# A change to a kernel

A Trainium2 kernel in Tile for eight cores. Each change is traced through the code before it is run; then its result is given, and at the end why.

## The inputs

From the reference program:

~~~python
kernel_name = 'mk_vit_tower_cls_d1_tok_img1024_r4_31c033'
~~~

The reference program's inputs, by name, type and shape, before any split over the cores:

~~~text
x: bfloat16 [64, 3, 96, 96]
cls_tok: bfloat16 [1, 1, 256]
L0_tok_W: bfloat16 [256, 768]
L0_tok_b: bfloat16 [256]
L0_tok_pos_embd: bfloat16 [1, 36, 256]
L0_attn_Wq: bfloat16 [256, 256]
L0_attn_Wk: bfloat16 [256, 256]
L0_attn_Wv: bfloat16 [256, 256]
L0_attn_Wo: bfloat16 [256, 256]
L0_ffn_gate_w: bfloat16 [16, 256]
L0_ffn_gate_bias: bfloat16 [16]
L0_ffn_w1: bfloat16 [16, 128, 256]
L0_ffn_w2: bfloat16 [16, 256, 128]
L0_ffn_w3: bfloat16 [16, 128, 256]
L0_ffn_ws1: bfloat16 [128, 256]
L0_ffn_ws2: bfloat16 [256, 128]
L0_ffn_ws3: bfloat16 [128, 256]
~~~

## The kernel

This version passes the check below.

~~~python
from contextlib import ExitStack
from concourse import bass, mybir
from concourse.replica_groups import get_cc_xor_peer_info
BF = mybir.dt.bfloat16
F32 = mybir.dt.float32
ALU = mybir.AluOpType
ACTF = mybir.ActivationFunctionType
AX = mybir.AxisListType
ET = mybir.EngineType
TILES = [(0, 3), (3, 3), (6, 2)]
BIG = 1.0e30
def input_shard_spec():
    e = ("core_a", "core_b", "hbm")
    return {
        "x": (e, None, None, None),
        "L0_ffn_w1": (e, None, None),
        "L0_ffn_w2": (e, None, None),
        "L0_ffn_w3": (e, None, None),
    }
def kernel(tc, ins, outs):
    nc = tc.nc
    ins = {k: v[tuple(slice(None) for _ in v.shape)] for k, v in ins.items()}
    out = outs[0][:, :, :]
    x = ins["x"]
    PE, V, S, G = nc.tensor, nc.vector, nc.scalar, nc.gpsimd
    with ExitStack() as ctx:
        const = ctx.enter_context(tc.tile_pool(name="const", bufs=1))
        work = ctx.enter_context(tc.tile_pool(name="work", bufs=2))
        small = ctx.enter_context(tc.tile_pool(name="small", bufs=6))
        hpool = ctx.enter_context(tc.tile_pool(name="hp", bufs=17))
        dpool = ctx.enter_context(tc.tile_pool(name="dram", bufs=1, space=bass.MemoryType.DRAM))
        psh = ctx.enter_context(tc.psum_pool(name="psh", bufs=1))
        psb = ctx.enter_context(tc.psum_pool(name="psb", bufs=1))
        turns, order = [0], [0, 1, 2, 3, 4]
        def ps(shape, dt=F32, bank=None):
            if bank is None:
                bank = order[turns[0] % 5]
                turns[0] += 1
            return psb.tile(shape, dt, name=f"b{bank}", tag=f"b{bank}")
        def f32(t):
            names = "abcde"[:len(t.shape) - 1]
            return t.rearrange(f"p {' '.join(names)} -> p ({' '.join(names)})").bitcast(F32)
        xs = const.tile([96, 3, 768], BF, name="xs")
        xv = x.rearrange("b c h w -> (b c h w)").rearrange("(j p f) -> p j f", j=3, p=96)
        for j in range(3):
            nc.sync.dma_start(out=xs[:, j, :], in_=xv[:, j, :])
        W_sb = const.tile([128, 2, 768], BF, name="W_sb")
        Wt_ = ins["L0_tok_W"].rearrange("(a p) d -> p a d", p=128)
        for a in range(2):
            nc.sync.dma_start(out=W_sb[:, a], in_=Wt_[:, a])
        w13 = const.tile([128, 2, 2, 256], BF, name="w13")
        w2n = const.tile([128, 2, 2, 128], BF, name="w2n")
        nc.sync.dma_start(out=w13[:, 0], in_=ins["L0_ffn_w1"].rearrange("e i d -> i e d"))
        nc.sync.dma_start(out=w13[:, 1], in_=ins["L0_ffn_w3"].rearrange("e i d -> i e d"))
        nc.sync.dma_start(out=w2n[:], in_=ins["L0_ffn_w2"].rearrange("e (a p) i -> p e a i", p=128))
        wz = const.tile([128, 256], BF, name="wz")
        V.memset(wz[:], 0.0)
        zt = const.tile([128, 1], F32, name="zt")
        V.memset(zt[:], 0.0)
        posb = const.tile([128, 256], BF, name="posb")
        V.memset(posb[:], 0.0)
        nc.sync.dma_start(out=posb[0:1, :], in_=ins["cls_tok"][0])
        nc.sync.dma_start(out=posb[1:37, :], in_=ins["L0_tok_pos_embd"][0])
        nc.sync.dma_start(out=posb[37:38, :], in_=ins["L0_tok_b"].unsqueeze(0))
        Wq = const.tile([128, 2, 256], BF, name="Wq")
        Wk = const.tile([128, 2, 256], BF, name="Wk")
        Wv = const.tile([128, 2, 256], BF, name="Wv")
        Wo = const.tile([128, 2, 256], BF, name="Wo")
        for t, n in ((Wk, "Wk"), (Wq, "Wq"), (Wv, "Wv"), (Wo, "Wo")):
            nc.sync.dma_start(out=t[:], in_=ins["L0_attn_" + n].rearrange("(a p) d -> p a d", p=128))
        gw = const.tile([16, 256], BF, name="gw")
        nc.sync.dma_start(out=gw[:], in_=ins["L0_ffn_gate_w"])
        gbias = const.tile([128, 16], BF, name="gbias")
        nc.sync.dma_start(out=gbias[:], in_=ins["L0_ffn_gate_bias"].partition_broadcast(128))
        ws13 = const.tile([128, 2, 256], BF, name="ws13")
        ws2 = const.tile([128, 2, 128], BF, name="ws2")
        nc.sync.dma_start(out=ws13[:, 0], in_=ins["L0_ffn_ws1"])
        nc.sync.dma_start(out=ws13[:, 1], in_=ins["L0_ffn_ws3"])
        nc.sync.dma_start(out=ws2[:], in_=ins["L0_ffn_ws2"].rearrange("(a p) i -> p a i", p=128))
        ident = const.tile([128, 128], BF, name="ident")
        G.memset(f32(ident[:]), 0.0)
        G.affine_select(out=ident[:], in_=ident[:], compare_op=ALU.not_equal, fill=1.0,
                        base=0, pattern=[[-1, 128]], channel_multiplier=1)
        nident = const.tile([128, 128], BF, name="nident")
        G.memset(f32(nident[:]), 0.0)
        G.affine_select(out=nident[:], in_=nident[:], compare_op=ALU.not_equal, fill=-1.0,
                        base=0, pattern=[[-1, 128]], channel_multiplier=1)
        sel_t = const.tile([128, 296], BF, name="sel")
        G.memset(sel_t[:].bitcast(F32), 0.0)
        sel = sel_t[:].rearrange("p (b n) -> p b n", n=37)
        G.affine_select(out=sel, in_=sel, compare_op=ALU.not_equal, fill=1.0,
                        base=-37, pattern=[[0, 8], [0, 37]], channel_multiplier=1)
        G.memset(sel[:, :, 0:1], 0.0)
        for r in (0, 64):
            G.affine_select(out=sel, in_=sel, compare_op=ALU.not_equal, fill=1.0,
                            base=-r, pattern=[[0, 8], [-1, 37]], channel_multiplier=1)
        patchT = const.tile([128, 6, 8, 37], BF, name="patchT")
        G.memset(patchT[:, :, :, 0:1], 0.0)
        mhalf = const.tile([128, 1], F32, name="mhalf")
        G.memset(mhalf[:], -0.5)
        hm = const.tile([128, 8], F32, name="hm")
        G.memset(hm[:], 1.0)
        G.affine_select(out=hm[:], in_=hm[:], compare_op=ALU.is_ge, fill=0.0,
                        base=0, pattern=[[-16, 8]], channel_multiplier=1)
        G.affine_select(out=hm[:], in_=hm[:], compare_op=ALU.is_ge, fill=0.0,
                        base=15, pattern=[[16, 8]], channel_multiplier=-1)
        hm4 = const.tile([128, 4], F32, name="hm4")
        G.tensor_tensor(out=hm4[:], in0=hm[:, 0:4], in1=hm[:, 4:8], op=ALU.add)
        cmask = const.tile([128, 37], BF, name="cmask")
        G.memset(cmask[:], 0.0)
        for r in (0, 64):
            G.affine_select(out=cmask[r:r + 64], in_=cmask[r:r + 64], compare_op=ALU.is_ge, fill=-BIG,
                            base=0, pattern=[[-1, 37]], channel_multiplier=1)
        pexp = []
        for T in range(3):
            t = const.tile([111, 18, 37], BF, name=f"pexp{T}")
            G.memset(t[:, 16:18, :], 0.0)
            pexp.append(t)
        qz = const.tile([128, 2, 8 * 148], BF, name="qz")
        V.memset(qz[:], 0.0)
        ptz = [const.tile([111, 6, 462], BF, name=f"ptz{T}") for T in range(3)]
        for T in range(2):
            S.copy(out=f32(ptz[T][:]), in_=zt[:111].broadcast_to([111, 1386]))
        vexp_t = const.tile([111, 8 * 306], BF, name="vexp")
        vexp = vexp_t[:].rearrange("p (b r g d) -> p b r g d", b=8, r=3, g=6)
        vsb = const.tile([111, 3, 3, 6, 17], BF, name="vsb")
        vdram = dpool.tile([296, 3, 6, 17], BF, name="vdram")
        gb05 = const.tile([128, 16], F32, name="gb05")
        gs8 = const.tile([128, 3, 8], F32, name="gs8")
        ob = const.tile([128, 3, 256], BF, name="ob")
        oall = const.tile([128, 3, 7, 256], BF, name="oall")
        G.memset(f32(ptz[2][:]), 0.0)
        G.memset(vexp_t[:].bitcast(F32), 0.0)
        G.memset(vsb[:, :, :, 5, 0:16], 0.0)
        G.memset(vsb[:, :, :, :, 16], 1.0)
        G.memset(gs8[:], -BIG)
        def filler(n, rhs, K, bank=None):
            if n:
                fill = ps([128, 256], F32, bank)
                for _ in range(n):
                    PE.matmul(fill[:], lhsT=wz[:K, 0:128], rhs=rhs, start=True, stop=True, skip_group_check=True)
        filler(14, wz[:], 128)
        xsv = xs[:].rearrange("p j (ph wp pw) -> p j wp ph pw", ph=8, wp=6)
        xg = const.tile([96, 3, 6, 8, 16], BF, name="xg")
        for j in range(3):
            V.tensor_copy(out=xg[:, j], in_=xsv[:, j])
        pT4 = patchT[:].rearrange("p (c u) b n -> p c u b n", u=2)
        pTf = patchT[:].rearrange("p k b n -> p k (b n)")
        sel_f = sel_t[:]
        WT = const.tile([128, 6, 2, 128], BF, name="WT")
        WTf = WT[:].rearrange("p k a e -> p k (a e)")
        wmine = const.tile([128, 2, 6, 128], BF, name="wmine")
        h_ps = []
        with tc.manual_schedule(engines={ET.PE}):
            for wp in range(6):
                p = ps([128, 8, 3, 6, 2], BF)
                pf = p[:].rearrange("p b c h u -> p (b c h u)")
                for j in range(3):
                    PE.transpose(pf[:, j * 96:(j + 1) * 96],
                                 xg[:, j, wp].rearrange("p a b -> p (a b)"), ident[0:96, 0:96])
                for u in range(2):
                    dst = pT4[:, :, u, :, 1 + wp:37:6]
                    src = p[:, :, :, :, u].rearrange("p b c h -> p c b h")
                    if u == 0 and wp % 3 < 2:
                        V.tensor_copy(out=dst, in_=src)
                    else:
                        S.copy(out=dst, in_=src)
            for k0 in (0, 3):
                p = psh.tile([128, 3, 2, 128], BF, name=f"w{k0}", tag=f"h{k0 // 3}")
                for k in range(3):
                    for a in range(2):
                        PE.transpose(p[:, k, a, :], W_sb[:, a, (k0 + k) * 128:(k0 + k + 1) * 128], ident[:])
                V.tensor_copy(out=WT[:, k0:k0 + 3], in_=p[:])
            for e in range(2):
                if e == 0:
                    p = psh.tile([128, 6, 128], BF, name="wm", tag="h2")
                else:
                    p = ps([128, 6, 128], BF)
                for m in range(2):
                    for a in range(2):
                        PE.transpose(p[:, 2 * m + a], w13[:, m, e, a * 128:(a + 1) * 128], ident[:])
                for a in range(2):
                    PE.transpose(p[:, 4 + a], w2n[:, e, a, :], ident[:])
                S.copy(out=wmine[:, e], in_=p[:])
            for T in range(3):
                h_ps.append(psh.tile([128, 256], F32, name=f"h{T}", tag=f"h{T}"))
            for T, (b0, ni) in enumerate(TILES):
                P, t0 = ni * 37, b0 * 37
                for k in range(6):
                    PE.matmul(h_ps[T][:P, :], lhsT=pTf[:, k, t0:t0 + P], rhs=WTf[:, k, :], start=(k == 0), stop=False)
                PE.matmul(h_ps[T][:P, :], lhsT=sel_f[:, t0:t0 + P], rhs=posb[:], start=False, stop=True)
            filler(8, WT[:, 0].rearrange("p a e -> p (a e)"), 128)
        walls = [const.tile([128, 8, 768], BF, name=f"wall{e}") for e in range(2)]
        def broadcast(e):
            with tc.collective(replica_groups=[list(range(8))], shared_outs=[walls[e][:]], sems=1) as cc:
                inc = cc.remote_dma_broadcast_einops(walls[e][:], wmine[:, e].rearrange("p s i -> p (s i)"),
                                                     remote_sem=cc.sems[0], repeat="R p f -> S p R f")
                cc.wait_inc(cc.sems[0], inc, acquire=[walls[e][:]])
        broadcast(0)
        xnT = const.tile([128, 2, 296], BF, name="xnT")
        x2T = const.tile([128, 2, 296], BF, name="x2T")
        kT = const.tile([128, 2, 296], BF, name="kT")
        kexp = const.tile([128, 2, 4, 296], BF, name="kexp")
        gT = const.tile([128, 2, 16], BF, name="gT")
        sts, mvs, rss, nbs, xns = {}, {}, {}, {}, {}
        sps, mxs, qps, os_, rcs, ons, oTs = {}, {}, {}, {}, {}, {}, {}
        def span(T):
            b0, ni = TILES[T]
            return b0, ni, ni * 37, b0 * 37
        def stats(T):
            stats_a(T)
            stats_b(T)
        def stats_a(T):
            P = span(T)[2]
            st = small.tile([128, 6], F32, name="st")
            V.bn_stats(out=st[:P], in_=h_ps[T][:P, :])
            sts[T] = st
        def stats_b(T):
            stats_c(T)
            stats_d(T)
        def stats_c(T):
            P, st = span(T)[2], sts[T]
            mv = small.tile([128, 2], F32, name="mv")
            V.bn_aggr(out=mv[:P], in_=st[:P])
            mvs[T] = mv
        def stats_d(T):
            P, mv = span(T)[2], mvs[T]
            rs = small.tile([128, 1], F32, name="rs")
            V.tensor_scalar(out=mv[:P, 1:2], in0=mv[:P, 1:2], scalar1=1e-5, scalar2=None, op0=ALU.add)
            G.tensor_tensor(out=rs[:P], in0=mv[:P, 1:2], in1=mhalf[:P], op=ALU.pow)
            rss[T] = rs
        def negmean(T):
            P = span(T)[2]
            nb = small.tile([128, 1], F32, name="nb")
            V.tensor_scalar(out=nb[:P], in0=mvs[T][:P, 0:1], scalar1=rss[T][:P], scalar2=-1.0, op0=ALU.mult, op1=ALU.mult)
            nbs[T] = nb
        def norm(T, act=False):
            P = span(T)[2]
            xn = work.tile([128, 256], BF, name="xn", bufs=3)
            if act:
                S.activation(out=xn[:P], in_=h_ps[T][:P, :], func=ACTF.Identity, scale=rss[T][:P], bias=nbs[T][:P])
            else:
                V.tensor_scalar(out=xn[:P], in0=h_ps[T][:P, :], scalar1=mvs[T][:P, 0:1], scalar2=rss[T][:P],
                                op0=ALU.subtract, op1=ALU.mult)
            xns[T] = xn
        def turn(T, dst, copy, bank):
            P, t0 = span(T)[2:]
            p = ps([128, 2, 112], BF, bank)
            for a in range(2):
                PE.transpose(p[:, a, :P], xns[T][:P, a * 128:(a + 1) * 128], ident[:P, :P])
            copy(out=dst[:, :, t0:t0 + P], in_=p[:, :, :P])
        def values(T, bank, copy):
            b0, ni, P, t0 = span(T)
            p = ps([128, 256], F32, bank)
            for a in range(2):
                PE.matmul(p[:P], lhsT=xnT[:, a, t0:t0 + P], rhs=Wv[:, a, :], start=(a == 0), stop=(a == 1))
            copy(out=vsb[:P, T, :, 0:5, 0:16], in_=p[:P, 0:240].rearrange("p (g r d) -> p r g d", r=3, d=16))
            copy(out=vsb[:P, T, 0, 5, 0:16], in_=p[:P, 240:256])
            nc.sync.dma_start(out=vdram[t0:t0 + P], in_=vsb[:P, T])
        def spread_values(lo, hi):
            for r in range(3):
                nc.sync.dma_start(out=vexp[r * 37:(r + 1) * 37, lo:hi, r].rearrange("k b g d -> k b (g d)"),
                                  in_=vdram[lo * 37:hi * 37, r].rearrange("(b k) g d -> k b (g d)", k=37))
        def projection(W, c, bank):
            p = ps([128, 296], F32, bank)
            for a in range(2):
                PE.matmul(p[:], lhsT=W[:, a, c * 128:(c + 1) * 128], rhs=xnT[:, a, :], start=(a == 0), stop=(a == 1))
            return p
        def mask_keys(c, ms):
            for m in ms:
                V.tensor_scalar(out=kexp[:, c, m, :], in0=kT[:, c, :], scalar1=hm4[:, m:m + 1], scalar2=None, op0=ALU.mult)
        def spread_queries(c):
            S.mul(out=qz[:, c].rearrange("p (b s) -> p b s", s=148)[:, :, :37],
                  in_=qps[c][:].rearrange("p (b t) -> p b t", t=37), mul=0.25)
        def scores(T, j, bank):
            b0, ni, P, t0 = span(T)
            s = ps([111, 2, 4, 37], F32, bank)
            PE.matmul(s[:P].rearrange("p c m k -> p (c m k)"), lhsT=sel_t[64 * j:64 * j + 64, t0:t0 + P],
                      rhs=cmask[64 * j:64 * j + 64].unsqueeze(1).broadcast_to([64, 8, 37]), start=True, stop=True)
            sps[T, j] = s
        def scores_of(T, j, c):
            b0, ni, P, t0 = span(T)
            for i in range(ni):
                b = b0 + i
                PE.matmul(sps[T, j][:P, c].rearrange("p m k -> p (m k)"),
                          lhsT=qz[64 * j:64 * j + 64, c, b * 148 - 37 * i:b * 148 - 37 * i + P],
                          rhs=kexp[64 * j:64 * j + 64, c, :, b * 37:(b + 1) * 37],
                          start=False, stop=True, skip_group_check=True)
        def maxima(T, j):
            P = span(T)[2]
            mx = small.tile([111, 8], BF, name="mx")
            V.tensor_reduce(out=mx[:P], in_=sps[T, j][:P].rearrange("p c m k -> p (c m) k"), axis=AX.X, op=ALU.max)
            mxs[T, j] = mx
        def shift(T, j):
            P = span(T)[2]
            PE.matmul(sps[T, j][:P].rearrange("p c m k -> p (c m k)"), lhsT=nident[:P, :P],
                      rhs=mxs[T, j][:P].unsqueeze(2).broadcast_to([P, 8, 37]), start=False, stop=True, skip_group_check=True)
        def exps(T, j):
            P = span(T)[2]
            S.activation(out=pexp[T][:P, 0:16].rearrange("p (c j m) k -> p c j m k", j=2, m=4)[:, :, j],
                         in_=sps[T, j][:P], func=ACTF.Exp)
        def probsT(T, bank, copies):
            P, ni = span(T)[2], span(T)[1]
            pef = pexp[T][:].rearrange("p h k -> p (h k)")
            pt = ps([111, 6, 112], BF, bank)
            for g in range(6):
                PE.transpose(pt[:, g, :P], pef[:P, g * 111:g * 111 + 111], ident[:P, :P])
            dst = ptz[T][:, :, :148 * ni].rearrange("p g (i s) -> p g i s", s=148)[:, :, :, :37]
            src = pt[:, :, 0:P].rearrange("p g (i t) -> p g i t", t=37)
            n = 6 // len(copies)
            for j, copy in enumerate(copies):
                copy(out=dst[:, j * n:(j + 1) * n], in_=src[:, j * n:(j + 1) * n])
        def attend(T, bank):
            b0, ni, P, t0 = span(T)
            o = ps([128, 18, 17], F32, bank)
            of = o[:].rearrange("p h d -> p (h d)")
            for g in range(6):
                for i in range(ni):
                    PE.matmul(of[:, g * 51:g * 51 + 51], lhsT=ptz[T][:, g, i * 111:i * 111 + 128],
                              rhs=vexp[:, b0 + i, :, g, :],
                              start=(i == 0), stop=(i == ni - 1))
            os_[T] = o
        def recip(T):
            P, o = span(T)[2], os_[T]
            rc = small.tile([111, 16], F32, name="rc")
            V.reciprocal(out=rc[:P], in_=o[:P, 0:16, 16])
            rcs[T] = rc
        def scale(T):
            P, o, rc = span(T)[2], os_[T], rcs[T]
            on = work.tile([111, 16, 16], BF, name="on", bufs=3)
            V.tensor_tensor(out=on[:P], in0=o[:P, 0:16, 0:16], in1=rc[:P].unsqueeze(2).broadcast_to([P, 16, 16]), op=ALU.mult)
            ons[T] = on
        def oturn(T, copy, bank):
            P = span(T)[2]
            onf = ons[T][:].rearrange("p h d -> p (h d)")
            p = ps([128, 2, 112], BF, bank)
            for a in range(2):
                PE.transpose(p[:, a, :P], onf[:P, a * 128:(a + 1) * 128], ident[:P, :P])
            oT = work.tile([128, 2, 111], BF, name="oT", bufs=3)
            copy(out=oT[:, :, :P], in_=p[:, :, :P])
            oTs[T] = oT
        def project(T):
            P = span(T)[2]
            for a in range(2):
                PE.matmul(h_ps[T][:P, :], lhsT=oTs[T][:, a, :P], rhs=Wo[:, a, :], start=False, stop=(a == 1), skip_group_check=True)
        wsT = const.tile([128, 6, 128], BF, name="wsT")
        def shared_weights(bank):
            p = ps([128, 6, 128], BF, bank)
            for s_ in range(6):
                m, a = divmod(s_, 2)
                PE.transpose(p[:, s_], ws13[:, m, a * 128:(a + 1) * 128] if m < 2 else ws2[:, a, :], ident[:])
            return p
        def gate_logits(T):
            P, t0 = span(T)[2:]
            for a in range(2):
                PE.matmul(lg[:P, T, :], lhsT=x2T[:, a, t0:t0 + P], rhs=gT[:, a, :], start=(a == 0), stop=(a == 1))
        Vc, Sc = V.tensor_copy, S.copy
        with tc.manual_schedule(engines={ET.PE, ET.Activation, ET.DVE, ET.Pool}):
            stats(0)
            stats(1)
            negmean(0)
            stats(2)
            norm(0, act=True)
            norm(1)
            turn(0, xnT, Sc, 0)
            G.tensor_scalar(out=gb05[:], in0=gbias[:], scalar1=0.5, scalar2=None, op0=ALU.add)
            filler(2, xns[0][:111, :], 111, 3)
            norm(2)
            turn(1, xnT, Sc, 1)
            values(0, 4, Vc)
            turn(2, xnT, Sc, 2)
            values(1, 3, Sc)
            kp = [projection(Wk, 0, 0)]
            S.copy(out=kT[:, 0, :], in_=kp[0][:])
            mask_keys(0, (0, 1, 2, 3))
            kp.append(projection(Wk, 1, 1))
            S.copy(out=kT[:, 1, :], in_=kp[1][:])
            mask_keys(1, (0, 1, 2))
            qps[0] = projection(Wq, 0, 2)
            spread_queries(0)
            S.activation(out=kexp[:, 1, 3, :], in_=kp[1][:], func=ACTF.Copy, scale=hm4[:, 3:4])
            qps[1] = projection(Wq, 1, 3)
            spread_queries(1)
            values(2, 4, Sc)
            spread_values(0, 6)
            spread_values(6, 8)
            scores(0, 0, 0)
            scores(0, 1, 2)
            scores_of(0, 0, 0)
            scores_of(0, 1, 0)
            scores(1, 0, 1)
            scores(1, 1, 3)
            scores_of(0, 0, 1)
            maxima(0, 0)
            scores_of(0, 1, 1)
            maxima(0, 1)
            for j in range(2):
                scores_of(1, j, 0)
                scores_of(1, j, 1)
                maxima(1, j)
            for j in range(2):
                shift(0, j)
                exps(0, j)
            for j in range(2):
                scores(2, j, (4, 0)[j])
                scores_of(2, j, 0)
                scores_of(2, j, 1)
                maxima(2, j)
            gate0 = small.tile([111, 1], BF, name="gate0")
            G.tensor_copy(out=gate0[:74], in_=mxs[2, 1][:74, 0:1])
            broadcast(1)
            for j in range(2):
                shift(1, j)
                exps(1, j)
            probsT(0, 2, (Vc,))
            for j in range(2):
                shift(2, j)
                exps(2, j)
            probsT(1, 1, (Vc,))
            tl = const.tile([1, 1], F32, name="tl")
            S.activation(out=tl[:], in_=pexp[2][0:1, 15, 0:1], func=ACTF.Silu)
            attend(0, 3)
            recip(0)
            probsT(2, 0, (Vc,))
            attend(1, 4)
            scale(0)
            recip(1)
            p = ps([128, 2, 16], BF, 3)
            for a in range(2):
                PE.transpose(p[:, a], gw[:, a * 128:(a + 1) * 128], ident[:16, :16])
            S.copy(out=gT[:], in_=p[:])
            attend(2, 2)
            scale(1)
            recip(2)
            oturn(0, Sc, 1)
            scale(2)
            oturn(1, Sc, 0)
            project(0)
            oturn(2, Sc, 3)
            stats_a(0)
            project(1)
            stats_a(1)
            mv2 = small.tile([128, 2, 2], F32, name="mv2")
            rs2 = small.tile([128, 2], F32, name="rs2")
            for T in range(2):
                V.bn_aggr(out=mv2[:111, T], in_=sts[T][:111])
                mvs[T], rss[T] = mv2[:, T], rs2[:, T:T + 1]
            V.tensor_scalar(out=mv2[:111, :, 1], in0=mv2[:111, :, 1], scalar1=1e-5, scalar2=None, op0=ALU.add)
            G.tensor_tensor(out=rs2[:111], in0=mv2[:111, :, 1], in1=mhalf[:111].broadcast_to([111, 2]), op=ALU.pow)
            project(2)
            stats_a(2)
            stats_c(2)
            stats_d(2)
            negmean(0)
            p = shared_weights(4)
            norm(0, act=True)
            lg = ps([128, 3, 16], F32, 0)
            V.memset(lg[64:128], 0.0)
            norm(1)
            filler(11, ons[2][:].rearrange("p h d -> p (h d)")[:74], 74, 1)
            turn(0, x2T, Sc, 2)
            norm(2)
            turn(1, x2T, Sc, 3)
            turn(2, x2T, Vc, 1)
            gate_logits(0)
            gate_logits(1)
            gate_logits(2)
            V.tensor_copy(out=wsT[:, 0:3], in_=p[:, 0:3])
            V.tensor_copy(out=wsT[:, 3:6], in_=p[:, 3:6])
            N = 111
            th = const.tile([128, 3, 16], F32, name="th")
            S.activation(out=th[:N], in_=lg[:N], func=ACTF.Tanh, scale=0.5)
            sb = const.tile([128, 3, 4, 4], F32, name="sb")
            sbf = sb[:].rearrange("p t g e -> p t (g e)")
            V.scalar_tensor_tensor(out=sbf[:N], in0=th[:N], scalar=0.5, in1=gb05[:N].unsqueeze(1).broadcast_to([N, 3, 16]),
                                   op0=ALU.mult, op1=ALU.add)
            V.tensor_reduce(out=gs8[:N, :, 0:4], in_=sb[:N], axis=AX.X, op=ALU.max)
            m8 = const.tile([128, 3, 8], F32, name="m8")
            for T in range(3):
                V.max(out=m8[:N, T, :], in_=gs8[:N, T, :])
            V.memset(m8[:N, :, 2:8], -2 * BIG)
            gr = const.tile([128, 3, 8], F32, name="gr")
            for T in range(3):
                V.match_replace(out=gr[:N, T, :], in_to_replace=m8[:N, T, :], in_values=gs8[:N, T, :], imm_value=2 * BIG)
            pen = const.tile([128, 3, 4], F32, name="pen")
            V.tensor_scalar(out=pen[:N], in0=gr[:N, :, 0:4], scalar1=BIG, scalar2=-BIG, op0=ALU.is_lt, op1=ALU.mult)
            sm2 = const.tile([128, 3, 16], F32, name="sm2")
            V.tensor_tensor(out=sm2[:N].rearrange("p t (g e) -> p t g e", g=4), in0=sb[:N],
                            in1=pen[:N].unsqueeze(3).broadcast_to([N, 3, 4, 4]), op=ALU.add)
            n8 = const.tile([128, 3, 8], F32, name="n8")
            rep = const.tile([128, 3, 16], F32, name="rep")
            for T in range(3):
                V.max(out=n8[:N, T, :], in_=sm2[:N, T, :])
            V.memset(n8[:N, :, 4:8], -2 * BIG)
            for T in range(3):
                V.match_replace(out=rep[:N, T, :], in_to_replace=n8[:N, T, :], in_values=sm2[:N, T, :], imm_value=2 * BIG)
            sc = const.tile([128, 3, 16], F32, name="sc")
            sc_ins = G.tensor_scalar(out=sc[:N], in0=th[:N], scalar1=0.5, scalar2=0.5, op0=ALU.mult, op1=ALU.add)
            comb = const.tile([128, 3, 16], BF, name="comb")
            V.scalar_tensor_tensor(out=comb[:N], in0=rep[:N], scalar=BIG, in1=sc[:N], op0=ALU.is_gt, op1=ALU.mult)
            cT = const.tile([16, 3, 111], BF, name="cT")
            cdram = dpool.tile([16, 333], BF, name="cdram")
            cball = const.tile([128, 16, 296], BF, name="cball")
            def spread_comb():
                p = ps([16, 3, 112], BF)
                for T in range(3):
                    PE.transpose(p[:, T, :N], comb[:N, T, :], ident[:N, :N])
                V.tensor_copy(out=cT[:], in_=p[:, :, :N])
                nc.sync.dma_start(out=cdram[:], in_=cT[:].rearrange("e t n -> e (t n)"))
                rows = cdram[:].rearrange("(r e) t -> e r t", e=2)
                for k in range(4):
                    nc.sync.dma_start(out=cball[:, k * 4:(k + 1) * 4, :],
                                      in_=rows[k // 2, k % 2 * 4:k % 2 * 4 + 4, 0:296].partition_broadcast(128))
            wsrc = [walls[e // 8][:, e % 8, :] for e in range(16)]
            wsrc.append(wsT[:].rearrange("p s i -> p (s i)"))
            us, sls, hts = [], [], []
            turns[0], order[:] = 0, (2, 3, 1, 4, 0)
            def expert(e):
                w = wsrc[e]
                p1, p3 = ps([128, 296]), ps([128, 296])
                for p, o in ((p1, 0), (p3, 256)):
                    for a in range(2):
                        PE.matmul(p[:], lhsT=w[:, o + a * 128:o + (a + 1) * 128], rhs=x2T[:, a, :],
                                  start=(a == 0), stop=(a == 1))
                sl = hpool.tile([128, 296], BF, name="sl")
                S.activation(out=sl[:], in_=p1[:], func=ACTF.Silu)
                u = hpool.tile([128, 296], BF, name="u")
                S.copy(out=u[:], in_=p3[:])
                sls.append(sl)
                us.append(u)
            def hidden(*experts):
                for e in experts:
                    ht = hpool.tile([128, 296], BF, name="ht")
                    V.tensor_tensor(out=ht[:], in0=us[e][:], in1=sls[e][:], op=ALU.mult)
                    hts.append(ht)
            def weigh(*experts):
                for e in experts:
                    hc = hpool.tile([128, 296], BF, name="hc")
                    (G if e % 4 == 3 else V).tensor_tensor(out=hc[:], in0=cball[:, e], in1=hts[e][:], op=ALU.mult)
                    hts[e] = hc
            def y_matmul(T, e):
                P, t0 = span(T)[2:]
                PE.matmul(h_ps[T][:P, :], lhsT=hts[e][:, t0:t0 + P], rhs=wsrc[e][:, 512:768],
                          start=False, stop=(e == 16), skip_group_check=True)
            with tc.issue_after(sc_ins.ins):
                G.memset(f32(oall[:]), 0.0)
            for e in range(4):
                expert(e)
            hidden(0, 1)
            for e in range(4, 14):
                expert(e)
                if e == 5:
                    spread_comb()
                if e > 4:
                    hidden(e - 3)
            weigh(0, 1, 2, 3)
            expert(14)
            hidden(11, 12)
            weigh(4, 5, 6, 7)
            expert(15)
            hidden(13, 14)
            weigh(8, 9, 10, 11)
            expert(16)
            hidden(15, 16)
            weigh(12, 13, 14, 15)
            yt = ps([128, 2, 74])
            for e in range(17):
                y_matmul(0, e)
                for a in range(2):
                    PE.matmul(yt[:, a, :], lhsT=wsrc[e][:, 512 + a * 128:512 + (a + 1) * 128], rhs=hts[e][:, 222:296],
                              start=(e + a == 0), stop=(e == 16), skip_group_check=True)
            yts = const.tile([128, 2, 74], BF, name="yts")
            S.copy(out=yts[:], in_=yt[:])
            for e in range(8):
                y_matmul(1, e)
            for a in range(2):
                PE.matmul(h_ps[2][:74, a * 128:(a + 1) * 128], lhsT=yts[:, a, :], rhs=ident[:], start=False, stop=True,
                          skip_group_check=True)
            for e in range(8, 17):
                y_matmul(1, e)
        ov = out.rearrange("(r b) n d -> r (b n) d", r=8)
        with tc.collective(replica_groups=[list(range(8))], shared_outs=[oall[:]], sems=5) as cc:
            done = {}
            for T in (0, 2, 1):
                P, t0 = span(T)[2:]
                (S.copy if T == 2 else V.tensor_copy)(out=ob[:P, T, :], in_=h_ps[T][:P, :])
                for arm in tc.SwitchCoreId([ET.Pool, ET.SP], n=256):
                    rank = arm.logical % 8
                    peers = [get_cc_xor_peer_info(arm.logical - rank + r, r, node_id_4=arm.node_id_4) for r in range(8)]
                    if rank == 0:
                        nc.sync.dma_start(out=ov[0, t0:t0 + P, :], in_=ob[:P, T, :])
                        cc.wait_entry_barrier(synchronizes=[oall[:, T]])
                        cc.wait_inc(cc.sems[T], sum(bin(p.peer_dma_mask).count("1") for p in peers[1:]),
                                    acquire=[oall[:, T]])
                        nc.sync.dma_start(out=ov[1:8, t0:t0 + P, :].rearrange("r p d -> p r d"), in_=oall[:P, T])
                    else:
                        p = peers[rank]
                        n = bin(p.peer_dma_mask).count("1")
                        sent = done.setdefault(n, (*cc.sems, None)[3 + len(done)])
                        cc.remote_dma(oall[:P, T, rank - 1, :], ob[:P, T, :], remote_sem=cc.sems[T], pid=p.peer_pid,
                                      routing_id=p.peer_routing_id, dma_engine_mask=p.peer_dma_mask, local_sem=sent)
                        cc.wait_inc(sent, n, acquire_for_writing=[ob[:P, T, :]], block_collective=T == 1)
~~~

## The check

Each version is built for the chip and then run in the instruction-level simulator with its race detector on. The run must end, and the outputs must be finite and agree with the reference within bounds. A version can fail by a data race, a semaphore race, a deadlock, NaN or inf, wrong values, a read of memory that it has not written, or a refusal by the build. The simulator fills memory that was never written with NaN and refuses most reads of bytes that still belong to an earlier tile. Tile gives a tile its slot at its first write; tiles of one tag take their slots in the order in which the code first writes them, while other ready work may be reordered; a deadlock over slots is found when the kernel is built.

## Change 1, to the kernel above

~~~diff
--- before.py
+++ after.py
@@ -539,8 +539,8 @@
                     (G if e % 4 == 3 else V).tensor_tensor(out=hc[:], in0=cball[:, e], in1=hts[e][:], op=ALU.mult)
                     hts[e] = hc
             def y_matmul(T, e):
-                P, t0 = span(T)[2:]
-                PE.matmul(h_ps[T][:P, :], lhsT=hts[e][:, t0:t0 + P], rhs=wsrc[e][:, 512:768],
+                t0 = span(T)[3]
+                PE.matmul(h_ps[T][:], lhsT=hts[e][:, t0:t0 + 128], rhs=wsrc[e][:, 512:768],
                           start=False, stop=(e == 16), skip_group_check=True)
             with tc.issue_after(sc_ins.ins):
                 G.memset(f32(oall[:]), 0.0)
~~~

### Trace

1. The diff has one hunk, in `y_matmul`. `P` is dropped and `t0 = span(T)[3]`. The stationary slice becomes `hts[e][:, t0:t0 + 128]`, and the output becomes `h_ps[T][:]`, all 128 partitions of a PSUM tile with tag `h{T}`. The flags `start=False, stop=(e == 16)` and the moving operand are unchanged. No semaphore, pool tag or tile shape changes.

2. Which T values reach it? The calls are `y_matmul(0, e)` for e = 0..16, then `y_matmul(1, e)` for 0..7 and 8..16. T = 2 goes through `yt` and `yts`, whose matmul still names `h_ps[2][:74, ...]`. Only tags h0 and h1 are touched.

3. Does the wider stationary slice leave the tile? `span(0)` gives t0 = 0, so columns 0:128. `span(1)` gives t0 = 111, so columns 111:239. `ht` and `hc` are `[128, 296]`, so both slices stay inside. No T = 2 call exists that would reach 222:350.

4. Are those columns written? For e = 0..15, `weigh` writes `out=hc[:]` over 296 columns and then sets `hts[e] = hc`. For e = 16, `hidden(15, 16)` writes `out=ht[:]` in full. `cball[:, e]` is filled by four DMAs of four experts each, with columns 0:296. All stationary bytes are written.

5. Shape legality: K = 128 and M = 128, with lhsT `[128, 128]` and rhs `wsrc[e][:, 512:768]` of 256 columns. The output is `[128, 256]` F32, or 1024 bytes per partition, inside one bank. The operands are legal and space does not change.

6. Ordering: the wide writes remain TensorE writes. Later readers are `V.tensor_copy` of `h_ps[T][:P, :]` for T = 0 and 1, on the same tiles. Earlier readers are `stats_a` and `norm`, also on `[:P]`. These dependencies exist already because rows 0..110 overlap, so no new unordered pair appears.

7. What do partitions 111..127 of `h_ps[0]` hold? The quoted writers are `PE.matmul(h_ps[T][:P, :], ..., start=(k == 0), stop=False)`, the `posb` matmul with the same `[:P]`, and `project` with `h_ps[T][:P, :]`. P = 3·37 = 111 for both T = 0 and T = 1. No line before `y_matmul` writes rows 111..127 of tile `h0` or `h1`.

8. Who wrote those bytes physically? `psh` has bufs=1, and tag `h0` first served `p = psh.tile([128, 3, 2, 128], BF, name=f"w{k0}", tag=f"h{k0 // 3}")`. For k0 = 0 that is tag h0, and for k0 = 3 it is h1. The transposes fill 128 partitions × 768 bf16, or bytes 0..1535. The h tile covers bytes 0..1023. Rows 111..127 therefore still hold the weight transposes of tiles `w0` and `w3`.

9. Does `start=False` overwrite or add there? The k = 0 matmul with `start=True` clears the bits over ⌈111/32⌉·32 = 128 partitions, so a per-element reading would give a clear bit and a plain overwrite. The Trainium skill's PSUM page instead states that on trn2 the bit is one per 32-partition quadrant and fp32 column. Any matmul write sets it on the inactive partitions M..⌈M/32⌉·32−1 too, leaving their data untouched. The fourth quadrant is 96..127. Writing rows 96..110 over columns 0..255 sets the bits that also stand for 111..127.

10. The first `y_matmul(0, 0)` therefore adds on rows 111..127: it reads the old word, which belongs to `w0`, and accumulates. The middle trip e = 8 and last trip e = 16 add onto the result. T = 1 does the same over `w3`. The first access is a read of bytes still belonging to an earlier tile.

11. Would values suffer if the addition were let through? `ob[:P, T, :]` copies 111 rows only, and the DMAs use `[:P]`. The stale sums reach no output, so wrong values are not expected. The old bf16 pairs need not be NaN.

12. `attend` also uses a 128-column stationary slice, but its i = 0 matmul carries `start=True` onto all 128 partitions. Its later adds land on rows written in the same group. `y_matmul` has no such first write.

13. Weighing: operand bounds, ordering and output rows are clean. The one fault is accumulation on rows 111..127 of h0 and h1, met at `y_matmul(0, 0)` on every schedule under the quadrant-wide bits. The forecast is a refused read of another tile's data. The remaining doubt is whether the simulator keeps the bits per element, which would make it a harmless overwrite.

Verdict before the run: it reads memory that it has not written, or goes out of bounds (chance of passing: 36 in 100).

### Result

The version read memory that it had not written, or went out of bounds.

~~~text
concourse.bass_interp.WorkerFailure: Worker process crashed during simulation: 2 (exit code 1), 5 (exit code 1), 6 (exit code 1), 7 (exit code 1), 8 (exit code 1)
Worker 2 raised RuntimeError: Attempt to read data for psum tensor h0_308 (id: 12) accessed memory that's potentially conflicting with
- w0_276 (line 169, id: 8)
(The other workers' errors are in this exception's `raised`, and on stderr.)
~~~

## Why change 1 failed

Another version passed the same check. Against the failing version:

~~~diff
--- before.py
+++ after.py
@@ -185,7 +185,8 @@
             for T in range(3):
                 h_ps.append(psh.tile([128, 256], F32, name=f"h{T}", tag=f"h{T}"))
             for T, (b0, ni) in enumerate(TILES):
-                P, t0 = ni * 37, b0 * 37
+                t0 = b0 * 37
+                P = min(128, 296 - t0)
                 for k in range(6):
                     PE.matmul(h_ps[T][:P, :], lhsT=pTf[:, k, t0:t0 + P], rhs=WTf[:, k, :], start=(k == 0), stop=False)
                 PE.matmul(h_ps[T][:P, :], lhsT=sel_f[:, t0:t0 + P], rhs=posb[:], start=False, stop=True)
~~~

The message reports a read of PSUM tensor `h0_308` that conflicts with `w0_276`. The tile named `w0` has tag `h0`, in a pool with `bufs=1`. Its transposes fill 128 partitions and 3·2·128 bf16 = 1536 bytes, and tile `h0` (256 F32, 1024 bytes) later takes the same slot.

Before `y_matmul`, every write of `h_ps[0]` uses `[:P, :]` with P = 3·37 = 111: the patch and `posb` matmuls and `project`. Partitions 111..127 therefore still hold `w0`. The changed `PE.matmul(h_ps[T][:], ...)` with `start=False` accumulates there, so it reads the old bytes. The PSUM page supports an add: its `has_written` bit covers a quadrant and column, so writes to 96..110 also mark 111..127. That `y_matmul(0, 0)` is the access is likely; the message prints no instruction.

In the repair, `P = min(128, 296 - t0)` gives 128, 128 and 74, so the first group, `start=(k == 0)` included, writes all 128 rows of `h0` and `h1`. That cures the read: the extra rows hold defined sums.

A chip would add stale data on rows 111..127 of both tiles, but `ob[:P, T, :]` copies 111 rows and PSUM rows do not mix, so outputs are unharmed (not run). Only the checker objects.

The trace in hindsight. The forecast was right. Steps 7 to 10 decided it: rows 111..127 have no writer in tile `h0`, tag `h0` held `w0` before, and `start=False` adds there; the message names that pair of tiles. Step 13's doubt, "whether the simulator keeps the bits per element, which would make it a harmless overwrite", is settled as far as this run goes: the access was treated as a read. Step 10's "The first `y_matmul(0, 0)`" fits but is not named by the message. Step 11's claim that outputs are untouched follows from `ob[:P, T, :]`; no run of the failing version reached it.

To carry over. When an accumulating matmul (`start=False`) is widened to more partitions, check that the group's first matmul wrote those partitions in this tile, and which earlier tile of the same tag filled them otherwise.
